# A change to a kernel

A Trainium2 kernel in raw Bass. Each change is traced through the code before it is run; then its result is given, and at the end why.

## The inputs

From the reference program:

~~~python
kernel_name = 'mk_seq_postln_d2_jaxref_r8_f47c53'
~~~

The reference program's inputs, by name, type and shape:

~~~text
L0_attn_x: float32 [8, 1024, 128]
L0_attn_proj_local: float32 [128, 128]
L0_attn_proj_global: float32 [128, 128]
L0_attn_Wl_in: float32 [384, 128]
L0_attn_bl_in: float32 [384]
L0_attn_Wl_out: float32 [128, 128]
L0_attn_bl_out: float32 [128]
L0_attn_Wg_in: float32 [384, 128]
L0_attn_bg_in: float32 [384]
L0_attn_Wg_out: float32 [128, 128]
L0_attn_bg_out: float32 [128]
L0_attn_fusion_w: float32 [2]
L0_attn_ln_gamma: float32 [128]
L0_attn_ln_beta: float32 [128]
L0_ffn_W_r: float32 [128, 128]
L0_ffn_W_k: float32 [128, 128]
L0_ffn_W_v: float32 [128, 128]
L0_ffn_mu_r: float32 [128]
L0_ffn_mu_k: float32 [128]
L1_attn_Wq: float32 [128, 128]
L1_attn_bq: float32 [128]
L1_attn_Wk: float32 [128, 128]
L1_attn_bk: float32 [128]
L1_attn_Wv: float32 [128, 128]
L1_attn_bv: float32 [128]
L1_attn_Wo: float32 [128, 128]
L1_attn_bo: float32 [128]
L1_ffn_w1_w: float32 [512, 128]
L1_ffn_w1_s: float32 [512]
L1_ffn_w2_w: float32 [512, 128]
L1_ffn_w2_s: float32 [512]
L1_ffn_h1_w: float32 [512, 512]
L1_ffn_h1_s: float32 [512]
L1_ffn_h2_w: float32 [512, 512]
L1_ffn_h2_s: float32 [512]
L1_ffn_w3_w: float32 [128, 512]
L1_ffn_w3_s: float32 [128]
~~~

## The kernel

This version passes the check below. Parts that the changes do not touch are left out, as marked.

~~~python
from contextlib import ExitStack
import numpy as np
import concourse.bass as bass
from concourse import mybir
F32 = mybir.dt.float32
BF16 = mybir.dt.bfloat16
F16 = mybir.dt.float16
I32 = mybir.dt.int32
F32R = mybir.dt.float32r
ALU = mybir.AluOpType
ACT = mybir.ActivationFunctionType
AX = mybir.AxisListType
P = 128
BATCH, SEQ = 8, 1024
TILES = BATCH * SEQ // P
UNITS = 2 * TILES
PER_BATCH = SEQ // P
HEADS, HD = 16, 8
RING = 4
J = 4
G = HEADS // J
HIDDEN = 512
HC = HIDDEN // P
GT = 4
GROUPS = TILES // GT
NE = HD + 1
EPS = 1e-5
EPS_LINEAR = 1e-6
VP = 3
NV = VP * HD + 1
SHIFT = 4.875
SPLIT = [(0, 6), (6, 11), (11, 16)]
W4_UP, W4_H1 = 0, 2 * HIDDEN
W4_H2 = W4_H1 + HC * HIDDEN
W4_DOWN = W4_H2 + HC * HIDDEN
W4_END = W4_DOWN + HC * P
C_ID, C_UT, C_LT, C_ONE, C_TRI = 0, P, 2 * P, 3 * P, 4 * P
C_MQ = C_TRI + P
C_MK = C_MQ + J
C_MM = C_MK + G
C_END = C_MM + HEADS
# ... lines 42 to 55 left out
def wait(eng, sem, value):
    if not isinstance(value, int) or value > 0:
        eng.wait_ge(sem, value)
class Chain:
    def __init__(self, eng, sem):
        self.eng, self.sem, self.base, self.k, self.past = eng, sem, 0, 0, 0
    def __call__(self, ins):
        self.k += 1
        ins.then_inc(self.sem, 1)
        self.eng.wait_ge(self.sem, self.past + (self.base + self.k))
    def before(self, passed, links):
        self.base, self.k = self.base + self.k, 0
        self.past = passed * links
    def after(self, passes, links):
        assert self.k == links, (self.k, links)
        self.base, self.k, self.past = self.base + links * passes, 0, 0
def there(t, count=TILES):
    return not isinstance(t, int) or 0 <= t < count
def windows(eng, steps, chain=None, links=0):
    for w in (-1, 0, 1):
        steps(w, w % 2)
    with eng.Fori(1, TILES // 2 - 1) as n:
        if chain:
            chain.before(n - 1, links)
        steps(2 * n, 0)
        steps(2 * n + 1, 1)
    if chain:
        chain.after(TILES // 2 - 2, links)
    for w in range(TILES - 2, TILES + 2):
        steps(w, w % 2)
def tile_of(X, t):
    return X[:, bass.ds(t, 1), :].rearrange("p a n -> p (a n)")
def build(nc, a, out):
    with ExitStack() as ctx:
        def sb(name, shape, dt=F32):
            return ctx.enter_context(nc.sbuf_tensor(name, shape, dt))
        def sem(name):
            return ctx.enter_context(nc.semaphore(name))
        psum = [ctx.enter_context(nc.psum_tensor(f"bank{i}", [P, 512], F32)) for i in range(8)]
        X = sb("X", [P, TILES, P])
        cst = sb("cst", [P, C_END])
        ident = cst[:, C_ID:C_ID + P]
        upper = cst[:, C_UT:C_UT + P]
        lower = cst[:, C_LT:C_LT + P]
        ones = cst[:, C_ONE:C_ONE + P]
# ... lines 101 to 105 left out
        loads = []
        def load(name, shape, src):
            t = sb(name, shape)
            loads.append((t[:], src))
            return t
# ... lines 111 to 122 left out
        wvT = load("wvT", [P, P], a["wvT"])
        mu = load("mu", [P, 2], a["mu"])
        wqkvT = sb("wqkvT", [P, 3, P])
        bqkv = sb("bqkv", [P, 3, P])
        for i, n in enumerate("qkv"):
            loads.append((wqkvT[:, i, :], a[f"lw{n}T"]))
            loads.append((bqkv[:, i, :], a[f"lb{n}"].partition_broadcast(P)))
        woT = load("woT", [P, P], a["lwoT"])
        bo = load("bo", [P, P], a["lbo"].partition_broadcast(P))
        w4 = sb("w4", [P, W4_END])
        w4h = sb("w4h", [P, W4_END], F32R)
        w4l = sb("w4l", [P, W4_END], F32R)
        low_any = sb("low_any", [P, 1])
        low_count = sb("low_count", [1, 1])
        for n, at, rows in (("w1T", W4_UP, P), ("w2T", W4_UP + HIDDEN, P), ("h1T", W4_H1, HIDDEN), ("h2T", W4_H2, HIDDEN)):
            cols = slice(at, at + rows // P * HIDDEN)
            loads.append((w4[:, cols].rearrange("p (c n) -> p c n", n=HIDDEN), a[n].rearrange("(c p) n -> p c n", p=P)))
        loads.append((w4[:, W4_DOWN:W4_END].rearrange("p (c n) -> p c n", n=P), a["w3T"].rearrange("(c p) n -> p c n", p=P)))
        scol = load("scol", [P, 4, HC], a["scol"])
        s3 = load("s3", [P, P], a["w3_s"].partition_broadcast(P))
        weights_in, x_in, consts_ready = sem("weights_in"), sem("x_in"), sem("consts_ready")
        setup_pe, setup_act, setup_dve = sem("setup_pe"), sem("setup_act"), sem("setup_dve")
        w4_high, w4_ready = sem("w4_high"), sem("w4_ready")
        low_counted, low_known = sem("low_counted"), sem("low_known")
        dve_own, pool_own, act_own = sem("dve_own"), sem("pool_own"), sem("act_own")
        stored = sem("stored")
# ... lines 149 to 155 left out
        omu = sb("omu", [P, 2])
        halfs = sb("halfs", [P, 2, HC])
        fb1 = sb("fb1", [P, P])
        st6 = sb("st6", [P, GT, 6])
        rs = sb("rs", [P, GT])
        mvp = [sb(f"mvp{i}", [P, GT, 2]) for i in range(2)]
        xg = sb("xg", [P, GT * P])
        zt = [sb(f"zt{i}", [P, GT, P]) for i in range(2)]
        own_stage = ctx.enter_context(ExitStack())
        def st(name, shape, dt=F32):
            return own_stage.enter_context(nc.sbuf_tensor(name, shape, dt))
# ... lines 167 to 177 left out
        probs = st("probs", [P, 2, G, J * P])
# ... lines 179 to 201 left out
        z_ready, z_stats, x1_ready = sem("z_ready"), sem("z_stats"), sem("x1_ready")
        PJ, M, S, OB, TR, Y = psum[0], psum[1:3], psum[3:5], psum[5], psum[6], psum[7]
# ... lines 204 to 206 left out
        tmp = [st(f"tmp{i}", [P, GT * P]) for i in range(2)]
        ka = st("ka", [P, GT * P])
        th = st("th", [P, GT * P])
        f_xg, f_tr, f_xs, f_mix, f_k, f_ka, f_r, f_th, f_v, f_z, f_stats, x2_ready = map(sem, (
            "f_xg", "f_tr", "f_xs", "f_mix", "f_k", "f_ka", "f_r", "f_th", "f_v", "f_z", "f_stats", "x2_ready"))
        own_stage.close()
        xg3 = [st(f"xg3{i}", [P, P]) for i in range(2)]
        xT3 = st("xT3", [P, P])
        qkv3 = [st(f"qkv3{i}", [P, 3, P]) for i in range(2)]
        va3 = [st(f"va3{i}", [P, HEADS, NE]) for i in range(4)]
        mn3 = st("mn3", [P, 2, P])
        ex3 = st("ex3", [P, 2, P])
        phi = [st(f"phi{i}", [P, 2, P]) for i in range(4)]
        kv = [st(f"kv{i}", [P, HEADS, NE, HD]) for i in range(2)]
        prod = st("prod", [P, HEADS, NE, HD])
        num = st("num", [P, HEADS, NE])
        rec3 = st("rec3", [P, HEADS])
        den3 = st("den3", [P, HEADS])
        o3 = st("o3", [P, P])
        oT3 = st("oT3", [P, P])
        z3 = [st(f"z3{i}", [P, P]) for i in range(2)]
        (l_xg, l_tr, l_xT, l_qkv, l_bias, l_min, l_exp, l_phi, l_kv, l_cum, l_read, l_yread, l_o, l_oT, l_oTs,
         l_y, l_z, l_stats, x3_ready) = map(sem, (
            "l_xg", "l_tr", "l_xT", "l_qkv", "l_bias", "l_min", "l_exp", "l_phi", "l_kv", "l_cum", "l_read", "l_yread",
            "l_o", "l_oT", "l_oTs", "l_y", "l_z", "l_stats", "x3_ready"))
        own_stage.close()
        xTh = st("xTh", [P, GT * P], F32R)
        xTl = st("xTl", [P, GT * P], F32R)
# ... lines 235 to 246 left out
        def _(sp):
# ... lines 248 to 250 left out
            for b in range(BATCH):
                ts = slice(b * PER_BATCH, (b + 1) * PER_BATCH)
                sp.dma_start(X[:, ts, :], x_tok[:, ts, :]).then_inc(x_in, 16)
            with sp.Fori(1, TILES) as w:
                sp.wait_ge(qkv_done, 2 * w)
                sp.dma_start(xTw[:], xT_win[:, bass.ds(w, 1), :].rearrange("p a n -> p (a n)")).then_inc(xT_in, 16)
            with sp.Fori(0, GROUPS) as g:
                sp.wait_ge(x4_ready, g + 1)
                sp.dma_start(out_tok[:, bass.ds(g * GT, GT), :], X[:, bass.ds(g * GT, GT), :]).then_inc(stored, 16)
            sp.wait_ge(stored, 16 * GROUPS)
        @block.tensor
        def _(pe):
# ... lines 263 to 279 left out
            def turn_max(u, b):
                pe.wait_ge(max_ready, u + 1)
                wait(pe, onT_ready, u - 2)
                pe.transpose(TR[:].bitcast(BF16)[:, 0:P], mx[b][:], ident_b[:]).then_inc(mT_done, 1)
# ... lines 284 to 292 left out
            def values(u, b, g):
                if g == 0:
                    wait(pe, o_read, u)
                    pe.wait_ge(v_ready, u + 1)
                pe.wait_ge(high_ready, G * u + g + 1)
                pe.wait_ge(lo_ready[g // 2], 2 * u + g % 2 + 1)
                for j in range(J):
                    h = G * g + j
                    cols = slice(j * P, (j + 1) * P)
                    pe.matmul(OB[:, h * NV:(h + 1) * NV], prh[:, b, g, cols], vs[b][:, h, :], start=True, stop=False)
                    mm = pe.matmul(OB[:, h * NV:(h + 1) * NV], prl[:, b, g, cols], vs[b][:, h, :], start=False, stop=True)
                if g == G - 1:
                    mm.then_inc(o_done, 1)
            def turn_out(u, b):
                pe.wait_ge(on_ready, u + 1)
                pe.wait_ge(mxT_ready, u + 3 if there(u + 2, UNITS) else UNITS)
                wait(pe, onT_ready, u)
                pe.transpose(TR[:, 0:P], on[b][:], ident).then_inc(oT_done, 1)
# ... lines 311 to 346 left out
                        values(u, b, 0)
                        values(u, b, 1)
            windows(pe, steps)
            pe.wait_ge(w4_ready, W4_END // HIDDEN + 1)
            pe.matmul(psum[7][:, 0:1], ones, low_any[:], start=True, stop=True).then_inc(low_counted, 1)
            K2, R2, V2, T2 = psum[0:4]
            pe.wait_ge(x1_ready, TILES)
            def turn_x2(g):
                pe.wait_ge(f_xg, g + 1)
                wait(pe, f_xs, g)
                for t in range(GT):
                    mm = pe.transpose(T2[:, t * P:(t + 1) * P], xg[:, t * P:(t + 1) * P], ident)
                mm.then_inc(f_tr, 1)
            def shift_ffn(g, ahead=True):
                pe.wait_ge(f_mix, g + 1)
                wait(pe, f_ka, g)
                pe.matmul(K2[:], wkT[:], xmix[1][:], start=True, stop=True).then_inc(f_k, 1)
                wait(pe, f_th, g)
                for t in range(GT):
                    mm = pe.matmul(R2[:, t * P:(t + 1) * P], xmix[0][:, t * P:(t + 1) * P], wrT[:], start=True, stop=True)
                mm.then_inc(f_r, 1)
                if ahead:
                    turn_x2(g + 1)
                pe.wait_ge(f_ka, g + 1)
                wait(pe, f_z, g)
                for t in range(GT):
                    mm = pe.matmul(V2[:, t * P:(t + 1) * P], ka[:, t * P:(t + 1) * P], wvT[:], start=True, stop=True)
                mm.then_inc(f_v, 1)
# ... lines 375 to 377 left out
                shift_ffn(2 * n + 1)
            shift_ffn(GROUPS - 2)
            shift_ffn(GROUPS - 1, ahead=False)
            XT, QKV, SUMS, OT, Y3 = psum[0], psum[1], psum[2:5], psum[5], psum[6]
            pe.wait_ge(x2_ready, GROUPS)
            def turn_x3(t, k):
                pe.wait_ge(l_xg, t + 1)
                wait(pe, l_xT, t)
                pe.transpose(XT[:, 0:P], xg3[k % 2][:], ident).then_inc(l_tr, 1)
            def project3(t):
                pe.wait_ge(l_xT, t + 1)
                wait(pe, l_bias, t)
                pe.matmul(QKV[:, 0:3 * P], xT3[:], wqkvT[:].rearrange("p c n -> p (c n)"),
                          start=True, stop=True).then_inc(l_qkv, 1)
            def sums(t, k, part, matrix, start):
                lo, hi = SPLIT[part]
                return pe.matmul(SUMS[part][:, 0:(hi - lo) * NE * HD], matrix,
                                 kv[k % 2][:, lo:hi].rearrange("p h e d -> p (h e d)"),
                                 start=start, stop=True, skip_group_check=True)
            def upto(t, k, part):
                if part == 0:
                    pe.wait_ge(l_kv, t + 1)
                wait(pe, l_read, 3 * (t - 1) + part + 1)
                sums(t, k, part, upper, start=k == 0).then_inc(l_cum, 1)
            def behind(t, k, part):
                pe.wait_ge(l_read, 3 * t + part + 1)
                sums(t, k, part, lower, start=False)
            def turn_o3(t):
                pe.wait_ge(l_o, t + 1)
                wait(pe, l_oTs, t)
                pe.transpose(OT[:, 0:P], o3[:], ident).then_inc(l_oT, 1)
            def out_project3(t):
                pe.wait_ge(l_oTs, t + 1)
                wait(pe, l_yread, t)
                pe.matmul(Y3[:, 0:P], oT3[:], woT[:], start=True, stop=True).then_inc(l_y, 1)
            def batch3(n):
                for k in range(PER_BATCH):
                    t = PER_BATCH * n + k
                    if there(t + 2):
                        turn_x3(t + 2, k)
                    upto(t, k, 0)
                    upto(t, k, 1)
                    if there(t + 2):
                        project3(t + 2)
                    upto(t, k, 2)
                    if there(t - 1):
                        turn_o3(t - 1)
                    if k < PER_BATCH - 1:
                        for part in range(3):
                            behind(t, k, part)
                    if there(t - 1):
                        out_project3(t - 1)
# ... lines 430 to 441 left out
            def products(bank, pairs, parts, turned=False, ready=None):
                for c, (w, x) in enumerate(pairs):
                    if ready:
                        pe.wait_ge(ready[0], ready[1] + (c + 1))
                    for n, (i, j) in enumerate(parts):
                        ab = (x[j], w[i]) if turned else (w[i], x[j])
                        mm = pe.matmul(bank, *ab, start=c == 0 and n == 0, stop=c == len(pairs) - 1 and n == len(parts) - 1)
                return mm
# ... lines 450 to 512 left out
        def _(act):
            act.wait_ge(setup_dve, 1)
            act.activation(fsm[:, 4:6], fsm[:, 2:4], ACT.Exp).then_inc(setup_act, 1)
            def exp_scores(u, b, g):
                act.wait_ge(s_done, G * u + g + 1)
                act.activation(probs[:, b, g, :], S[g % 2][:], ACT.Exp).then_inc(probs_ready, 1)
                act.activation(prh[:, b, g, :], S[g % 2][:], ACT.Exp).then_inc(high_ready, 1)
            def read_out(u, b):
                act.wait_ge(oT_done, u + 1)
                act.activation(onT[b][:], TR[:, 0:P], ACT.Copy).then_inc(onT_ready, 1)
# ... lines 523 to 539 left out
                    if there(u, UNITS):
                        exp_scores(u, b, 3)
            windows(act, steps)
            def split_w4(c):
                cols = slice(c * HIDDEN, (c + 1) * HIDDEN)
                act.activation(w4h[:, cols], w4[:, cols], ACT.Copy).then_inc(w4_high, 1)
            for c in range(W4_END // HIDDEN):
                split_w4(c)
            K2, R2, T2 = psum[0], psum[1], psum[3]
            own = Chain(act, act_own)
            act.wait_ge(x1_ready, TILES)
            def stage_x(g, turned, ready):
                wait(act, turned, g)
                act.activation(xg[:].rearrange("p (t n) -> p t n", t=GT), X[:, bass.ds(GT * g, GT), :], ACT.Copy).then_inc(ready, 1)
            def read_xT2(g, h):
                act.wait_ge(f_tr, g + 1)
                wait(act, f_mix, g - 1)
                if h:
                    act.activation(xs[1][:, 0:1], xs[0][:, GT * P:GT * P + 1], ACT.Copy)
                act.activation(xs[h][:, 1:1 + GT * P], T2[:], ACT.Copy).then_inc(f_xs, 1)
            def group2(g, h, ahead=True, further=True):
                act.wait_ge(f_k, g + 1)
                wait(act, f_v, g)
                own(act.activation(ka[:], K2[:], ACT.Relu))
                act.activation(ka[:], ka[:], ACT.Square).then_inc(f_ka, 1)
                if ahead:
                    read_xT2(g + 1, 1 - h)
                if further:
                    stage_x(g + 2, f_tr, f_xg)
                act.wait_ge(f_r, g + 1)
                wait(act, f_z, g)
                act.activation(th[:], R2[:], ACT.Tanh, scale=0.5).then_inc(f_th, 1)
            stage_x(0, f_tr, f_xg)
            read_xT2(0, 0)
            stage_x(1, f_tr, f_xg)
            group2(0, 0)
            group2(1, 1)
            with act.Fori(1, BATCH - 1) as n:
                own.before(n - 1, 2)
                group2(2 * n, 0)
                group2(2 * n + 1, 1)
            own.after(BATCH - 2, 2)
            group2(GROUPS - 2, 0, further=False)
            group2(GROUPS - 1, 1, ahead=False, further=False)
            XT, OT = psum[0], psum[5]
            act.wait_ge(x2_ready, GROUPS)
            def stage_x3(t, k):
                wait(act, l_tr, t - 1)
                act.activation(xg3[k % 2][:], tile_of(X, t), ACT.Copy).then_inc(l_xg, 1)
            def read_x3(t):
                act.wait_ge(l_tr, t + 1)
                wait(act, l_qkv, t)
                act.activation(xT3[:], XT[:, 0:P], ACT.Copy).then_inc(l_xT, 1)
            def exp3(t):
                act.wait_ge(l_min, t + 1)
                wait(act, l_phi, t)
                act.activation(ex3[:], mn3[:], ACT.Exp).then_inc(l_exp, 1)
            def read_o3(t):
                act.wait_ge(l_oT, t + 1)
                wait(act, l_y, t)
                act.activation(oT3[:], OT[:, 0:P], ACT.Copy).then_inc(l_oTs, 1)
            def batch3(n):
                for k in range(PER_BATCH):
                    t = PER_BATCH * n + k
                    if there(t + 2):
                        read_x3(t + 2)
                    if there(t + 3):
                        stage_x3(t + 3, k + 1)
                    if there(t + 2):
                        exp3(t + 2)
                    if there(t - 1):
                        read_o3(t - 1)
            stage_x3(0, 0)
            stage_x3(1, 1)
            read_x3(0)
            stage_x3(2, 0)
            exp3(0)
            read_x3(1)
            exp3(1)
            batch3(0)
            with act.Fori(1, BATCH - 1) as n:
                batch3(n)
# ... lines 622 to 625 left out
            def read_x4(g):
                act.wait_ge(g_tr, g + 1)
                act.activation(xTh[:], T4[:], ACT.Copy).then_inc(g_xTh, 1)
            def gate_tanh(g, o):
                act.wait_ge(g_u, HC * g + o + 1)
                wait(act, g_gate, HC * g + o - 1)
                act.activation(th4[o % 2][:], U4[o % 2][:], ACT.Tanh, scale=halfs[:, 0, o:o + 1]).then_inc(g_th, 1)
            def round_gated(g, o):
                act.wait_ge(g_gate, HC * g + o + 1)
                act.activation(hah[:, o, :], gated[o % 2][:], ACT.Copy).then_inc(g_hah, 1)
# ... lines 636 to 643 left out
            def split_other(split):
                return g_hc if split is g_hb else g_hb
# ... lines 646 to 683 left out
        def _(dve):
# ... lines 685 to 691 left out
            link(dve.tensor_reduce(fsm[:, 0:1], fw[:], AX.X, ALU.max))
            dve.tensor_scalar(fsm[:, 2:4], fw[:], fsm[:, 0:1], None, ALU.subtract).then_inc(setup_dve, 1)
            dve.tensor_copy(ident_b[:], ident)
            dve.tensor_copy(pick_b[:], cst[:, C_MM:C_END].unsqueeze(2).to_broadcast([P, HEADS, P]))
            dve.tensor_copy(tri_b[:], cst[:, C_TRI:C_TRI + P].unsqueeze(1).to_broadcast([P, J, P]))
            dve.tensor_scalar(omu[:], mu[:], -1.0, 1.0, ALU.mult, ALU.add)
            link(dve.tensor_tensor(halfs[:, 1, :], scol[:, 0, :], scol[:, 1, :], ALU.mult))
            dve.tensor_scalar(halfs[:, 0, :], scol[:, 0, :], 0.5, None, ALU.mult)
            link(dve.tensor_scalar(halfs[:, 1, :], halfs[:, 1, :], 0.5, None, ALU.mult))
            dve.wait_ge(setup_act, 1)
# ... lines 702 to 713 left out
            def over(mask, n):
                return cst[:, mask:mask + n].unsqueeze(2).to_broadcast([P, n, P])
            def copies(bank, n):
                return bank.unsqueeze(1).to_broadcast([P, n, P])
# ... lines 718 to 726 left out
            def reduce_max(u, b, j):
                dve.wait_ge(mq_done, J * u + j + 1)
                dve.tensor_reduce(m32[b][:, j, :], M[j % 2][:].rearrange("p (g k) -> p g k", g=G),
                                  AX.X, ALU.max, negate=True).then_inc(m_reduced, 1)
# ... lines 731 to 736 left out
            def low_part(u, b, g):
                dve.wait_ge(high_ready, G * u + g + 1)
                dve.tensor_tensor(prl[:, b, g, :], probs[:, b, g, :], prh[:, b, g, :], ALU.subtract).then_inc(lo_ready[1], 1)
            def read_max(u, b):
                dve.wait_ge(mT_done, u + 1)
                dve.tensor_copy(mxT[b][:], TR[:].bitcast(BF16)[:, 0:P]).then_inc(mxT_ready, 1)
# ... lines 743 to 789 left out
            LINKS = 4
            windows(dve, steps, link, LINKS)
            V2 = psum[2]
            def statistics(z, m, count, done):
                for t in range(count):
                    dve.bn_stats(st6[:, t, :], z[:, t, :])
                dve.drain()
                for t in range(count):
                    last = dve.bn_aggr(m[:, t, :], st6[:, t, :])
                last.then_inc(done, 1)
            def mix(g, h):
                dve.wait_ge(f_xs, g + 1)
                wait(dve, f_r, g)
                for i in range(2):
                    last = dve.tensor_scalar(tmp[i][:], xs[h][:, 0:GT * P], omu[:, i:i + 1], None, ALU.mult)
                link(last)
                for i in range(2):
                    last = dve.scalar_tensor_tensor(out=xmix[i][:], in0=xs[h][:, 1:1 + GT * P], scalar=mu[:, i:i + 1],
                                                    in1=tmp[i][:], op0=ALU.mult, op1=ALU.add)
                last.then_inc(f_mix, 1)
            def group2(g, h, ahead=True):
                if ahead:
                    mix(g + 1, 1 - h)
                dve.wait_ge(f_v, g + 1)
                dve.wait_ge(f_th, g + 1)
                wait(dve, x2_ready, g - 1)
                z = zt[h][:]
                dve.scalar_tensor_tensor(out=z.rearrange("p t n -> p (t n)"), in0=th[:], scalar=1.0, in1=V2[:],
                                         op0=ALU.add, op1=ALU.mult).then_inc(f_z, 1)
                dve.wait_ge(f_z, g + 1)
                link(dve.scalar_tensor_tensor(out=z, in0=z, scalar=0.5, in1=X[:, bass.ds(GT * g, GT), :],
                                              op0=ALU.mult, op1=ALU.add))
                statistics(z, mvp[h], GT, f_stats)
            for c in range(W4_END // HIDDEN):
                cols = slice(c * HIDDEN, (c + 1) * HIDDEN)
                dve.wait_ge(w4_high, c + 1)
                dve.tensor_tensor(w4l[:, cols], w4[:, cols], w4h[:, cols].bitcast(F32), ALU.subtract).then_inc(w4_ready, 1)
            dve.wait_ge(w4_ready, W4_END // HIDDEN)
            link(dve.tensor_scalar(w4[:], w4l[:].bitcast(F32), 0.0, None, ALU.not_equal))
            dve.tensor_reduce(low_any[:], w4[:], AX.X, ALU.max).then_inc(w4_ready, 1)
            dve.wait_ge(x1_ready, TILES)
            link(dve.memset(xs[0][:, 0:1], 0.0))
            dve.wait_ge(low_counted, 1)
            dve.tensor_copy(low_count[:], psum[7][0:1, 0:1]).then_inc(low_known, 1)
            mix(0, 0)
            group2(0, 0)
            group2(1, 1)
            LINKS = 4
            with dve.Fori(1, BATCH - 1) as n:
                link.before(n - 1, LINKS)
                group2(2 * n, 0)
                group2(2 * n + 1, 1)
            link.after(BATCH - 2, LINKS)
            group2(GROUPS - 2, 0)
            group2(GROUPS - 1, 1, ahead=False)
            QKV, SUMS, Y3 = psum[1], psum[2:5], psum[6]
            def features(t, k):
                dve.wait_ge(l_qkv, t + 1)
                wait(dve, l_kv, t - 3)
                i = k % 2
                dve.tensor_tensor(qkv3[i][:, 0:2, :], QKV[:, 0:2 * P].rearrange("p (c n) -> p c n", c=2),
                                  bqkv[:, 0:2, :], ALU.add)
                dve.tensor_tensor(va3[k % 4][:, :, 0:HD], QKV[:, 2 * P:3 * P].rearrange("p (h d) -> p h d", d=HD),
                                  bqkv[:, 2, :].rearrange("p (h d) -> p h d", d=HD), ALU.add).then_inc(l_bias, 1)
                dve.wait_ge(l_bias, t + 1)
                dve.tensor_scalar(mn3[:], qkv3[i][:, 0:2, :], 0.0, None, ALU.min).then_inc(l_min, 1)
            def elu(t, k):
                dve.wait_ge(l_exp, t + 1)
                dve.scalar_tensor_tensor(out=phi[k % 4][:], in0=qkv3[k % 2][:, 0:2, :], scalar=0.0, in1=ex3[:],
                                         op0=ALU.max, op1=ALU.add).then_inc(l_phi, 1)
            def attend(t, k, part):
                lo, hi = SPLIT[part]
                n = hi - lo
                dve.wait_ge(l_cum, 3 * t + part + 1)
                if part == 0:
                    dve.wait_ge(l_phi, t + 1)
                q = phi[k % 4][:, 0, lo * HD:hi * HD].rearrange("p (h d) -> p h d", d=HD)
                dve.tensor_tensor(prod[:, lo:hi], SUMS[part][:, 0:n * NE * HD].rearrange("p (h e d) -> p h e d", e=NE, d=HD),
                                  q.unsqueeze(2).to_broadcast([P, n, NE, HD]), ALU.mult).then_inc(l_read, 1)
            def quotient(t):
                dve.wait_ge(l_read, 3 * t + 3)
                link(dve.tensor_reduce(num[:], prod[:], AX.X, ALU.add))
                link(dve.tensor_scalar(den3[:].unsqueeze(2), num[:, :, HD:NE], EPS_LINEAR, None, ALU.add))
                link(dve.reciprocal(rec3[:], den3[:]))
                wait(dve, l_oT, t)
                dve.tensor_tensor(o3[:].rearrange("p (h d) -> p h d", d=HD), num[:, :, 0:HD],
                                  rec3[:].unsqueeze(2).to_broadcast([P, HEADS, HD]), ALU.mult).then_inc(l_o, 1)
            def residual3(t, k):
                dve.wait_ge(l_y, t + 1)
                wait(dve, x3_ready, t - 1)
                i = k % 2
                dve.tensor_tensor(z3[i][:], Y3[:, 0:P], bo[:], ALU.add).then_inc(l_yread, 1)
                dve.wait_ge(l_yread, t + 1)
                link(dve.tensor_tensor(z3[i][:], z3[i][:], tile_of(X, t), ALU.add))
                statistics(z3[i][:].unsqueeze(1), mvp[i], 1, l_stats)
            def batch3(n):
                for k in range(PER_BATCH):
                    t = PER_BATCH * n + k
                    attend(t, k, 0)
                    attend(t, k, 1)
                    if there(t + 2):
                        features(t + 2, k + 2)
                    attend(t, k, 2)
                    if there(t + 2):
                        elu(t + 2, k + 2)
                    quotient(t)
                    if there(t - 1):
                        residual3(t - 1, k - 1)
            dve.wait_ge(x2_ready, GROUPS)
            for i in range(4):
                link(dve.memset(va3[i][:], 1.0))
            for t in range(2):
                features(t, t)
                elu(t, t)
            batch3(0)
            LINKS = 4 * PER_BATCH
            with dve.Fori(1, BATCH - 1) as n:
                link.before(n - 1, LINKS)
                batch3(n)
# ... lines 909 to 912 left out
            def low_x(g):
                dve.wait_ge(g_xTh, g + 1)
                dve.tensor_tensor(xTl[:], T4[:], xTh[:].bitcast(F32), ALU.subtract).then_inc(g_xT, 1)
# ... lines 916 to 924 left out
            def low_hidden(g, o, high, low, done, ready):
                dve.wait_ge(done, HC * g + o + 1)
                dve.tensor_tensor(low[:, o, :], hid[o % 2][:], high[:, o, :].bitcast(F32), ALU.subtract).then_inc(ready, 1)
# ... lines 928 to 956 left out
            LINKS = HC
# ... lines 958 to 965 left out
        def _(pool):
# ... lines 967 to 969 left out
            def inverse_std(r, m, count):
                link(pool.tensor_tensor(r[:, 0:count].unsqueeze(2), m[:, 0:count, 1:2], eps[:, 0:count].unsqueeze(2), ALU.add))
                link(pool.tensor_tensor(r[:, 0:count], r[:, 0:count], half[:, 0:count], ALU.pow))
            def spread(col):
                return col.unsqueeze(2).to_broadcast([P, col.shape[1], P])
# ... lines 975 to 999 left out
            def low_part(u, b, g):
                pool.wait_ge(high_ready, G * u + g + 1)
                pool.tensor_tensor(prl[:, b, g, :], probs[:, b, g, :], prh[:, b, g, :], ALU.subtract).then_inc(lo_ready[0], 1)
# ... lines 1003 to 1012 left out
            LINKS = 2 * (7 + 2 * 3)
            windows(pool, steps, link, LINKS)
            def norm(stats, ready, n, z, m, first_tile, count):
                pool.wait_ge(stats, n + 1)
                inverse_std(rs, m, count)
                pool.tensor_tensor(z, z, spread(m[:, 0:count, 0]), ALU.subtract)
                pool.drain()
                pool.tensor_tensor(X[:, bass.ds(first_tile, count), :], z, spread(rs[:, 0:count]), ALU.mult).then_inc(ready, 1)
                pool.wait_ge(ready, n + 1)
# ... lines 1022 to 1025 left out
            link.after(BATCH, 4)
            def products(t, k):
                pool.wait_ge(l_phi, t + 1)
                wait(pool, l_y, 1 if isinstance(t, int) and t == 2 else t - 2)
                pool.tensor_tensor(kv[k % 2][:], va3[k % 4][:].unsqueeze(3).to_broadcast([P, HEADS, NE, HD]),
                                   phi[k % 4][:, 1, :].rearrange("p (h d) -> p h d", d=HD).unsqueeze(2)
                                   .to_broadcast([P, HEADS, NE, HD]), ALU.mult).then_inc(l_kv, 1)
            def batch3(n):
                for k in range(PER_BATCH):
                    t = PER_BATCH * n + k
                    if there(t + 1):
                        products(t + 1, k + 1)
                    if there(t - 1):
                        i = (k - 1) % 2
                        norm(l_stats, x3_ready, t - 1, z3[i][:].unsqueeze(1), mvp[i], t - 1, 1)
            products(0, 0)
            batch3(0)
            LINKS = 2 * PER_BATCH
            with pool.Fori(1, BATCH - 1) as n:
                link.before(n - 1, LINKS)
# ... lines 1046 to 1049 left out
            def low_gated(g):
                for o in range(HC):
                    pool.wait_ge(g_hah, HC * g + o + 1)
                    pool.tensor_tensor(hal[:, o, :], gated[o % 2][:], hah[:, o, :].bitcast(F32), ALU.subtract).then_inc(g_ha, 1)
# ... lines 1054 to 1060 left out
            LINKS = 2
# ... lines 1062 to 1067 left out
def kernel(**inputs):
# ... lines 1069 to 1094 left out
    dram = {n: nc.dram_tensor(f"in_{n}", t.shape, mybir.dt.from_np(t.dtype), kind="ExternalInput").ap()
            for n, t in arrays.items()}
    out = nc.dram_tensor("out_y", [BATCH * SEQ, P], F32, kind="ExternalOutput").ap()
# ... lines 1098 to 1101 left out
~~~

## The check

Each version is built for the chip and then run in the instruction-level simulator with its race detector on. The run must end, and the outputs must be finite and agree with the reference within bounds. A version can fail by a data race, a semaphore race, a deadlock, NaN or inf, wrong values, a read of memory that it has not written, or a refusal by the build. The simulator fills memory that was never written with NaN and refuses most reads of bytes that still belong to an earlier tile.

## Change 1, to the kernel above

~~~diff
--- before.py
+++ after.py
@@ -34,6 +34,7 @@
 W4_H2 = W4_H1 + HC * HIDDEN
 W4_DOWN = W4_H2 + HC * HIDDEN
 W4_END = W4_DOWN + HC * P
+PIECE = W4_END // BATCH
 C_ID, C_UT, C_LT, C_ONE, C_TRI = 0, P, 2 * P, 3 * P, 4 * P
 C_MQ = C_TRI + P
 C_MK = C_MQ + J
@@ -123,26 +124,26 @@
         wvT = load("wvT", [P, P], a["wvT"])
         mu = load("mu", [P, 2], a["mu"])
         wqkvT = sb("wqkvT", [P, 3, P])
-        bqkv = sb("bqkv", [P, 3, P])
+        bqkvo = sb("bqkvo", [P, 4, P])
         for i, n in enumerate("qkv"):
             loads.append((wqkvT[:, i, :], a[f"lw{n}T"]))
-            loads.append((bqkv[:, i, :], a[f"lb{n}"].partition_broadcast(P)))
+            loads.append((bqkvo[:, i, :], a[f"lb{n}"].partition_broadcast(P)))
         woT = load("woT", [P, P], a["lwoT"])
-        bo = load("bo", [P, P], a["lbo"].partition_broadcast(P))
-        w4 = sb("w4", [P, W4_END])
+        loads.append((bqkvo[:, 3, :], a["lbo"].partition_broadcast(P)))
+        b3 = sb("b3", [P, 4, P], BF16)
+        ones_b = sb("ones_b", [P, P], BF16)
+        upper_r = sb("upper_r", [P, P], F32R)
+        lower_r = sb("lower_r", [P, P], F32R)
         w4h = sb("w4h", [P, W4_END], F32R)
         w4l = sb("w4l", [P, W4_END], F32R)
-        low_any = sb("low_any", [P, 1])
+        low_any = sb("low_any", [P, BATCH])
+        low_sum = sb("low_sum", [P, 1])
         low_count = sb("low_count", [1, 1])
-        for n, at, rows in (("w1T", W4_UP, P), ("w2T", W4_UP + HIDDEN, P), ("h1T", W4_H1, HIDDEN), ("h2T", W4_H2, HIDDEN)):
-            cols = slice(at, at + rows // P * HIDDEN)
-            loads.append((w4[:, cols].rearrange("p (c n) -> p c n", n=HIDDEN), a[n].rearrange("(c p) n -> p c n", p=P)))
-        loads.append((w4[:, W4_DOWN:W4_END].rearrange("p (c n) -> p c n", n=P), a["w3T"].rearrange("(c p) n -> p c n", p=P)))
         scol = load("scol", [P, 4, HC], a["scol"])
         s3 = load("s3", [P, P], a["w3_s"].partition_broadcast(P))
         weights_in, x_in, consts_ready = sem("weights_in"), sem("x_in"), sem("consts_ready")
         setup_pe, setup_act, setup_dve = sem("setup_pe"), sem("setup_act"), sem("setup_dve")
-        w4_high, w4_ready = sem("w4_high"), sem("w4_ready")
+        w4_in, w4_high, w4_ready = sem("w4_in"), sem("w4_high"), sem("w4_ready")
         low_counted, low_known = sem("low_counted"), sem("low_known")
         dve_own, pool_own, act_own = sem("dve_own"), sem("pool_own"), sem("act_own")
         stored = sem("stored")
@@ -156,6 +157,7 @@
         omu = sb("omu", [P, 2])
         halfs = sb("halfs", [P, 2, HC])
         fb1 = sb("fb1", [P, P])
+        bsplit = sb("bsplit", [P, 4, P], BF16)
         st6 = sb("st6", [P, GT, 6])
         rs = sb("rs", [P, GT])
         mvp = [sb(f"mvp{i}", [P, GT, 2]) for i in range(2)]
@@ -207,17 +209,23 @@
         tmp = [st(f"tmp{i}", [P, GT * P]) for i in range(2)]
         ka = st("ka", [P, GT * P])
         th = st("th", [P, GT * P])
+        w4 = st("w4", [P, W4_END])
+        w4_loads = [(w4[:, W4_DOWN:W4_END].rearrange("p (c n) -> p c n", n=P), a["w3T"].rearrange("(c p) n -> p c n", p=P))]
+        for n, at, rows in (("w1T", W4_UP, P), ("w2T", W4_UP + HIDDEN, P), ("h1T", W4_H1, HIDDEN), ("h2T", W4_H2, HIDDEN)):
+            cols = slice(at, at + rows // P * HIDDEN)
+            w4_loads.append((w4[:, cols].rearrange("p (c n) -> p c n", n=HIDDEN), a[n].rearrange("(c p) n -> p c n", p=P)))
         f_xg, f_tr, f_xs, f_mix, f_k, f_ka, f_r, f_th, f_v, f_z, f_stats, x2_ready = map(sem, (
             "f_xg", "f_tr", "f_xs", "f_mix", "f_k", "f_ka", "f_r", "f_th", "f_v", "f_z", "f_stats", "x2_ready"))
         own_stage.close()
         xg3 = [st(f"xg3{i}", [P, P]) for i in range(2)]
         xT3 = st("xT3", [P, P])
-        qkv3 = [st(f"qkv3{i}", [P, 3, P]) for i in range(2)]
-        va3 = [st(f"va3{i}", [P, HEADS, NE]) for i in range(4)]
-        mn3 = st("mn3", [P, 2, P])
-        ex3 = st("ex3", [P, 2, P])
+        relu3 = [st(f"relu3{i}", [P, 2, P]) for i in range(2)]
+        ex3 = [st(f"ex3{i}", [P, 2, P]) for i in range(2)]
+        va3 = [st(f"va3{i}", [P, HEADS, NE]) for i in range(2)]
         phi = [st(f"phi{i}", [P, 2, P]) for i in range(4)]
         kv = [st(f"kv{i}", [P, HEADS, NE, HD]) for i in range(2)]
+        kvh = [st(f"kvh{i}", [P, HEADS, NE, HD], F32R) for i in range(2)]
+        kvl = [st(f"kvl{i}", [P, HEADS, NE, HD], F32R) for i in range(2)]
         prod = st("prod", [P, HEADS, NE, HD])
         num = st("num", [P, HEADS, NE])
         rec3 = st("rec3", [P, HEADS])
@@ -225,10 +233,10 @@
         o3 = st("o3", [P, P])
         oT3 = st("oT3", [P, P])
         z3 = [st(f"z3{i}", [P, P]) for i in range(2)]
-        (l_xg, l_tr, l_xT, l_qkv, l_bias, l_min, l_exp, l_phi, l_kv, l_cum, l_read, l_yread, l_o, l_oT, l_oTs,
-         l_y, l_z, l_stats, x3_ready) = map(sem, (
-            "l_xg", "l_tr", "l_xT", "l_qkv", "l_bias", "l_min", "l_exp", "l_phi", "l_kv", "l_cum", "l_read", "l_yread",
-            "l_o", "l_oT", "l_oTs", "l_y", "l_z", "l_stats", "x3_ready"))
+        (l_xg, l_tr, l_xT, l_qkv, l_qread, l_phi, l_kv, l_kvh, l_kvl, l_cum, l_ones,
+         l_read, l_yread, l_o, l_oT, l_oTs, l_y, l_z, l_stats, x3_ready) = map(sem, (
+            "l_xg", "l_tr", "l_xT", "l_qkv", "l_qread", "l_phi", "l_kv", "l_kvh", "l_kvl", "l_cum", "l_ones",
+            "l_read", "l_yread", "l_o", "l_oT", "l_oTs", "l_y", "l_z", "l_stats", "x3_ready"))
         own_stage.close()
         xTh = st("xTh", [P, GT * P], F32R)
         xTl = st("xTl", [P, GT * P], F32R)
@@ -254,6 +262,9 @@
             with sp.Fori(1, TILES) as w:
                 sp.wait_ge(qkv_done, 2 * w)
                 sp.dma_start(xTw[:], xT_win[:, bass.ds(w, 1), :].rearrange("p a n -> p (a n)")).then_inc(xT_in, 16)
+            sp.wait_ge(x1_ready, TILES)
+            for dst, src in w4_loads:
+                sp.dma_start(dst, src).then_inc(w4_in, 16)
             with sp.Fori(0, GROUPS) as g:
                 sp.wait_ge(x4_ready, g + 1)
                 sp.dma_start(out_tok[:, bass.ds(g * GT, GT), :], X[:, bass.ds(g * GT, GT), :]).then_inc(stored, 16)
@@ -347,8 +358,6 @@
                         values(u, b, 0)
                         values(u, b, 1)
             windows(pe, steps)
-            pe.wait_ge(w4_ready, W4_END // HIDDEN + 1)
-            pe.matmul(psum[7][:, 0:1], ones, low_any[:], start=True, stop=True).then_inc(low_counted, 1)
             K2, R2, V2, T2 = psum[0:4]
             pe.wait_ge(x1_ready, TILES)
             def turn_x2(g):
@@ -378,6 +387,8 @@
                 shift_ffn(2 * n + 1)
             shift_ffn(GROUPS - 2)
             shift_ffn(GROUPS - 1, ahead=False)
+            pe.wait_ge(w4_ready, BATCH + 1)
+            pe.matmul(psum[7][:, 0:1], ones, low_sum[:], start=True, stop=True).then_inc(low_counted, 1)
             XT, QKV, SUMS, OT, Y3 = psum[0], psum[1], psum[2:5], psum[5], psum[6]
             pe.wait_ge(x2_ready, GROUPS)
             def turn_x3(t, k):
@@ -386,22 +397,25 @@
                 pe.transpose(XT[:, 0:P], xg3[k % 2][:], ident).then_inc(l_tr, 1)
             def project3(t):
                 pe.wait_ge(l_xT, t + 1)
-                wait(pe, l_bias, t)
+                wait(pe, l_qread, t)
+                pe.matmul(QKV[:, 0:3 * P], ones_b[:], b3[:, 0:3, :].rearrange("p c n -> p (c n)"), start=True, stop=False)
                 pe.matmul(QKV[:, 0:3 * P], xT3[:], wqkvT[:].rearrange("p c n -> p (c n)"),
-                          start=True, stop=True).then_inc(l_qkv, 1)
-            def sums(t, k, part, matrix, start):
+                          start=False, stop=True).then_inc(l_qkv, 1)
+            def sums(k, part, matrix, start):
                 lo, hi = SPLIT[part]
-                return pe.matmul(SUMS[part][:, 0:(hi - lo) * NE * HD], matrix,
-                                 kv[k % 2][:, lo:hi].rearrange("p h e d -> p (h e d)"),
-                                 start=start, stop=True, skip_group_check=True)
+                for kvx in (kvh, kvl):
+                    mm = pe.matmul(SUMS[part][:, 0:(hi - lo) * NE * HD], matrix[:],
+                                   kvx[k % 2][:, lo:hi].rearrange("p h e d -> p (h e d)"),
+                                   start=start and kvx is kvh, stop=True, skip_group_check=True)
+                return mm
             def upto(t, k, part):
                 if part == 0:
-                    pe.wait_ge(l_kv, t + 1)
+                    pe.wait_ge(l_kvl, t + 1)
                 wait(pe, l_read, 3 * (t - 1) + part + 1)
-                sums(t, k, part, upper, start=k == 0).then_inc(l_cum, 1)
+                sums(k, part, upper_r, start=k == 0).then_inc(l_cum, 1)
             def behind(t, k, part):
                 pe.wait_ge(l_read, 3 * t + part + 1)
-                sums(t, k, part, lower, start=False)
+                sums(k, part, lower_r, start=False)
             def turn_o3(t):
                 pe.wait_ge(l_o, t + 1)
                 wait(pe, l_oTs, t)
@@ -409,7 +423,8 @@
             def out_project3(t):
                 pe.wait_ge(l_oTs, t + 1)
                 wait(pe, l_yread, t)
-                pe.matmul(Y3[:, 0:P], oT3[:], woT[:], start=True, stop=True).then_inc(l_y, 1)
+                pe.matmul(Y3[:, 0:P], ones_b[:], b3[:, 3, :], start=True, stop=False)
+                pe.matmul(Y3[:, 0:P], oT3[:], woT[:], start=False, stop=True).then_inc(l_y, 1)
             def batch3(n):
                 for k in range(PER_BATCH):
                     t = PER_BATCH * n + k
@@ -540,11 +555,6 @@
                     if there(u, UNITS):
                         exp_scores(u, b, 3)
             windows(act, steps)
-            def split_w4(c):
-                cols = slice(c * HIDDEN, (c + 1) * HIDDEN)
-                act.activation(w4h[:, cols], w4[:, cols], ACT.Copy).then_inc(w4_high, 1)
-            for c in range(W4_END // HIDDEN):
-                split_w4(c)
             K2, R2, T2 = psum[0], psum[1], psum[3]
             own = Chain(act, act_own)
             act.wait_ge(x1_ready, TILES)
@@ -569,20 +579,28 @@
                 act.wait_ge(f_r, g + 1)
                 wait(act, f_z, g)
                 act.activation(th[:], R2[:], ACT.Tanh, scale=0.5).then_inc(f_th, 1)
+            def split_w4(c):
+                cols = bass.ds(c * PIECE, PIECE)
+                act.activation(w4h[:, cols], w4[:, cols], ACT.Copy).then_inc(w4_high, 1)
             stage_x(0, f_tr, f_xg)
             read_xT2(0, 0)
             stage_x(1, f_tr, f_xg)
             group2(0, 0)
             group2(1, 1)
+            act.wait_ge(w4_in, 16 * len(w4_loads))
             with act.Fori(1, BATCH - 1) as n:
                 own.before(n - 1, 2)
                 group2(2 * n, 0)
+                split_w4(n - 1)
                 group2(2 * n + 1, 1)
             own.after(BATCH - 2, 2)
             group2(GROUPS - 2, 0, further=False)
+            split_w4(BATCH - 2)
+            split_w4(BATCH - 1)
             group2(GROUPS - 1, 1, ahead=False, further=False)
-            XT, OT = psum[0], psum[5]
+            XT, QKV, OT = psum[0], psum[1], psum[5]
             act.wait_ge(x2_ready, GROUPS)
+            act.wait_ge(low_known, 1)
             def stage_x3(t, k):
                 wait(act, l_tr, t - 1)
                 act.activation(xg3[k % 2][:], tile_of(X, t), ACT.Copy).then_inc(l_xg, 1)
@@ -590,10 +608,19 @@
                 act.wait_ge(l_tr, t + 1)
                 wait(act, l_qkv, t)
                 act.activation(xT3[:], XT[:, 0:P], ACT.Copy).then_inc(l_xT, 1)
-            def exp3(t):
-                act.wait_ge(l_min, t + 1)
-                wait(act, l_phi, t)
-                act.activation(ex3[:], mn3[:], ACT.Exp).then_inc(l_exp, 1)
+            def features(t, k):
+                act.wait_ge(l_qkv, t + 1)
+                wait(act, l_phi, t - 1)
+                wait(act, l_kv, t - 1)
+                qk = QKV[:, 0:2 * P].rearrange("p (c n) -> p c n", c=2)
+                act.activation(relu3[k % 2][:], qk, ACT.Relu)
+                act.activation(ex3[k % 2][:], qk, ACT.Exp)
+                act.activation(va3[k % 2][:, :, 0:HD], QKV[:, 2 * P:3 * P].rearrange("p (h d) -> p h d", d=HD),
+                               ACT.Copy).then_inc(l_qread, 1)
+            def round_kv(t, k):
+                act.wait_ge(l_kv, t + 1)
+                wait(act, l_cum, 3 * (t - 1) + 1)
+                act.activation(kvh[k % 2][:], kv[k % 2][:], ACT.Copy).then_inc(l_kvh, 1)
             def read_o3(t):
                 act.wait_ge(l_oT, t + 1)
                 wait(act, l_y, t)
@@ -601,21 +628,25 @@
             def batch3(n):
                 for k in range(PER_BATCH):
                     t = PER_BATCH * n + k
+                    if there(t + 1):
+                        round_kv(t + 1, k + 1)
                     if there(t + 2):
                         read_x3(t + 2)
                     if there(t + 3):
                         stage_x3(t + 3, k + 1)
-                    if there(t + 2):
-                        exp3(t + 2)
                     if there(t - 1):
                         read_o3(t - 1)
+                    if there(t + 2):
+                        features(t + 2, k + 2)
             stage_x3(0, 0)
             stage_x3(1, 1)
+            act.wait_ge(l_ones, 1)
             read_x3(0)
             stage_x3(2, 0)
-            exp3(0)
+            features(0, 0)
             read_x3(1)
-            exp3(1)
+            features(1, 1)
+            round_kv(0, 0)
             batch3(0)
             with act.Fori(1, BATCH - 1) as n:
                 batch3(n)
@@ -695,6 +726,18 @@
             dve.tensor_copy(pick_b[:], cst[:, C_MM:C_END].unsqueeze(2).to_broadcast([P, HEADS, P]))
             dve.tensor_copy(tri_b[:], cst[:, C_TRI:C_TRI + P].unsqueeze(1).to_broadcast([P, J, P]))
             dve.tensor_scalar(omu[:], mu[:], -1.0, 1.0, ALU.mult, ALU.add)
+            dve.tensor_copy(upper_r[:], upper)
+            dve.tensor_copy(lower_r[:], lower)
+            dve.memset(ones_b[:], 1.0)
+            link(dve.memset(b3[:], 0.0))
+            link(dve.tensor_copy(b3[0:1], bqkvo[0:1]))
+            bs, br = [probs[:, i, 0, :].rearrange("p (c n) -> p c n", n=P) for i in range(2)]
+            link(dve.tensor_copy(bsplit[:], bqkvo[:]))
+            link(dve.tensor_tensor(br, bqkvo[:], bsplit[:], ALU.subtract))
+            link(dve.tensor_copy(bsplit[:], br))
+            dve.tensor_copy(b3[32:33], bsplit[32:33])
+            link(dve.tensor_tensor(bs, br, bsplit[:], ALU.subtract))
+            dve.tensor_copy(b3[64:65], bs[64:65])
             link(dve.tensor_tensor(halfs[:, 1, :], scol[:, 0, :], scol[:, 1, :], ALU.mult))
             dve.tensor_scalar(halfs[:, 0, :], scol[:, 0, :], 0.5, None, ALU.mult)
             link(dve.tensor_scalar(halfs[:, 1, :], halfs[:, 1, :], 0.5, None, ALU.mult))
@@ -820,43 +863,40 @@
                 link(dve.scalar_tensor_tensor(out=z, in0=z, scalar=0.5, in1=X[:, bass.ds(GT * g, GT), :],
                                               op0=ALU.mult, op1=ALU.add))
                 statistics(z, mvp[h], GT, f_stats)
-            for c in range(W4_END // HIDDEN):
-                cols = slice(c * HIDDEN, (c + 1) * HIDDEN)
+            def low_w4(c):
+                cols = bass.ds(c * PIECE, PIECE)
                 dve.wait_ge(w4_high, c + 1)
-                dve.tensor_tensor(w4l[:, cols], w4[:, cols], w4h[:, cols].bitcast(F32), ALU.subtract).then_inc(w4_ready, 1)
-            dve.wait_ge(w4_ready, W4_END // HIDDEN)
-            link(dve.tensor_scalar(w4[:], w4l[:].bitcast(F32), 0.0, None, ALU.not_equal))
-            dve.tensor_reduce(low_any[:], w4[:], AX.X, ALU.max).then_inc(w4_ready, 1)
+                link(dve.tensor_tensor(w4l[:, cols], w4[:, cols], w4h[:, cols].bitcast(F32), ALU.subtract))
+                link(dve.tensor_scalar(w4[:, cols], w4l[:, cols].bitcast(F32), 0.0, None, ALU.not_equal))
+                dve.tensor_reduce(low_any[:, bass.ds(c, 1)], w4[:, cols], AX.X, ALU.max).then_inc(w4_ready, 1)
             dve.wait_ge(x1_ready, TILES)
             link(dve.memset(xs[0][:, 0:1], 0.0))
-            dve.wait_ge(low_counted, 1)
-            dve.tensor_copy(low_count[:], psum[7][0:1, 0:1]).then_inc(low_known, 1)
             mix(0, 0)
             group2(0, 0)
             group2(1, 1)
-            LINKS = 4
+            LINKS = 6
             with dve.Fori(1, BATCH - 1) as n:
                 link.before(n - 1, LINKS)
                 group2(2 * n, 0)
+                low_w4(n - 1)
                 group2(2 * n + 1, 1)
             link.after(BATCH - 2, LINKS)
             group2(GROUPS - 2, 0)
+            low_w4(BATCH - 2)
+            low_w4(BATCH - 1)
             group2(GROUPS - 1, 1, ahead=False)
-            QKV, SUMS, Y3 = psum[1], psum[2:5], psum[6]
-            def features(t, k):
-                dve.wait_ge(l_qkv, t + 1)
-                wait(dve, l_kv, t - 3)
-                i = k % 2
-                dve.tensor_tensor(qkv3[i][:, 0:2, :], QKV[:, 0:2 * P].rearrange("p (c n) -> p c n", c=2),
-                                  bqkv[:, 0:2, :], ALU.add)
-                dve.tensor_tensor(va3[k % 4][:, :, 0:HD], QKV[:, 2 * P:3 * P].rearrange("p (h d) -> p h d", d=HD),
-                                  bqkv[:, 2, :].rearrange("p (h d) -> p h d", d=HD), ALU.add).then_inc(l_bias, 1)
-                dve.wait_ge(l_bias, t + 1)
-                dve.tensor_scalar(mn3[:], qkv3[i][:, 0:2, :], 0.0, None, ALU.min).then_inc(l_min, 1)
+            dve.wait_ge(w4_ready, BATCH)
+            dve.tensor_reduce(low_sum[:], low_any[:], AX.X, ALU.max).then_inc(w4_ready, 1)
+            dve.wait_ge(low_counted, 1)
+            dve.tensor_copy(low_count[:], psum[7][0:1, 0:1]).then_inc(low_known, 1)
+            SUMS, Y3 = psum[2:5], psum[6]
             def elu(t, k):
-                dve.wait_ge(l_exp, t + 1)
-                dve.scalar_tensor_tensor(out=phi[k % 4][:], in0=qkv3[k % 2][:, 0:2, :], scalar=0.0, in1=ex3[:],
-                                         op0=ALU.max, op1=ALU.add).then_inc(l_phi, 1)
+                dve.wait_ge(l_qread, t + 1)
+                dve.scalar_tensor_tensor(out=phi[k % 4][:], in0=ex3[k % 2][:], scalar=1.0, in1=relu3[k % 2][:],
+                                         op0=ALU.min, op1=ALU.add).then_inc(l_phi, 1)
+            def low_kv(t, k):
+                dve.wait_ge(l_kvh, t + 1)
+                dve.tensor_tensor(kvl[k % 2][:], kv[k % 2][:], kvh[k % 2][:].bitcast(F32), ALU.subtract).then_inc(l_kvl, 1)
             def attend(t, k, part):
                 lo, hi = SPLIT[part]
                 n = hi - lo
@@ -878,31 +918,31 @@
                 dve.wait_ge(l_y, t + 1)
                 wait(dve, x3_ready, t - 1)
                 i = k % 2
-                dve.tensor_tensor(z3[i][:], Y3[:, 0:P], bo[:], ALU.add).then_inc(l_yread, 1)
+                dve.tensor_tensor(z3[i][:], Y3[:, 0:P], tile_of(X, t), ALU.add).then_inc(l_yread, 1)
                 dve.wait_ge(l_yread, t + 1)
-                link(dve.tensor_tensor(z3[i][:], z3[i][:], tile_of(X, t), ALU.add))
                 statistics(z3[i][:].unsqueeze(1), mvp[i], 1, l_stats)
             def batch3(n):
                 for k in range(PER_BATCH):
                     t = PER_BATCH * n + k
                     attend(t, k, 0)
                     attend(t, k, 1)
-                    if there(t + 2):
-                        features(t + 2, k + 2)
                     attend(t, k, 2)
+                    if there(t + 1):
+                        low_kv(t + 1, k + 1)
+                    quotient(t)
                     if there(t + 2):
                         elu(t + 2, k + 2)
-                    quotient(t)
                     if there(t - 1):
                         residual3(t - 1, k - 1)
             dve.wait_ge(x2_ready, GROUPS)
-            for i in range(4):
-                link(dve.memset(va3[i][:], 1.0))
-            for t in range(2):
-                features(t, t)
-                elu(t, t)
+            for i in range(2):
+                ins = dve.memset(va3[i][:], 1.0)
+            ins.then_inc(l_ones, 1)
+            elu(0, 0)
+            elu(1, 1)
+            low_kv(0, 0)
             batch3(0)
-            LINKS = 4 * PER_BATCH
+            LINKS = 3 * PER_BATCH
             with dve.Fori(1, BATCH - 1) as n:
                 link.before(n - 1, LINKS)
                 batch3(n)
@@ -1026,19 +1066,20 @@
             link.after(BATCH, 4)
             def products(t, k):
                 pool.wait_ge(l_phi, t + 1)
-                wait(pool, l_y, 1 if isinstance(t, int) and t == 2 else t - 2)
-                pool.tensor_tensor(kv[k % 2][:], va3[k % 4][:].unsqueeze(3).to_broadcast([P, HEADS, NE, HD]),
+                wait(pool, l_kvl, t - 1)
+                pool.tensor_tensor(kv[k % 2][:], va3[k % 2][:].unsqueeze(3).to_broadcast([P, HEADS, NE, HD]),
                                    phi[k % 4][:, 1, :].rearrange("p (h d) -> p h d", d=HD).unsqueeze(2)
                                    .to_broadcast([P, HEADS, NE, HD]), ALU.mult).then_inc(l_kv, 1)
             def batch3(n):
                 for k in range(PER_BATCH):
                     t = PER_BATCH * n + k
-                    if there(t + 1):
-                        products(t + 1, k + 1)
+                    if there(t + 2):
+                        products(t + 2, k + 2)
                     if there(t - 1):
                         i = (k - 1) % 2
                         norm(l_stats, x3_ready, t - 1, z3[i][:].unsqueeze(1), mvp[i], t - 1, 1)
             products(0, 0)
+            products(1, 1)
             batch3(0)
             LINKS = 2 * PER_BATCH
             with pool.Fori(1, BATCH - 1) as n:
~~~

### Trace

1. The diff, hunk by hunk.
 - `PIECE = W4_END // BATCH`.
 - `bqkvo` [P,4,P] replaces `bqkv` and `bo`. New: `b3`, `ones_b`, `upper_r`, `lower_r`, `bsplit`, `low_sum`, `low_any` [P,8], and semaphore `w4_in`.
 - `w4` moves into stage 2, with its own `w4_loads`.
 - Stage 3: `relu3`, two `ex3`, two `va3`, `kvh`, `kvl`; new semaphores `l_qread`, `l_kvh`, `l_kvl`, `l_ones`.
 - SP loads `w4` after `x1_ready`.
 - PE: the count matmul on psum[7] moves behind the FFN; bias matmuls join `project3` and `out_project3`; `sums` becomes two F32R matmuls.
 - ACT: `split_w4` per piece inside stage 2; `features` and `round_kv` replace `exp3`.
 - DVE: bias split in setup with `probs` as scratch, `low_w4`, new `elu`, `low_kv`, shorter `residual3`.
 - Pool: `products` runs two tiles ahead and waits on `l_kvl`.

2. Piece arithmetic. W4_H1 = 1024, W4_H2 = 3072, W4_DOWN = 5120, W4_END = 5632. PIECE = 704 and 8·704 = 5632, so no column is lost. The loop n = 1..6 gives c = 0..5, then 6 and 7 follow, on both ACT and DVE.

3. Does the late DMA hit live stage-1 bytes? SP waits `x1_ready, TILES`, the threshold at which PE, ACT and DVE enter stage 2. The stage-1 buffers `probs`, `prh` and `prl` feed z and then X before that increment. ACT waits `w4_in, 16 * len(w4_loads)` = 80, the full total of five DMAs. The Trainium skill's DMA page says that intermediate counts prove nothing; here only the full total is used. DVE touches `w4` only after `w4_high >= c+1`, an ACT increment behind that wait.

4. `low_w4` writes `w4[:, cols]` after ACT's copy of those columns completed. The subtraction and comparison are linked, and the reduction increments `w4_ready`. DVE waits 8, writes `low_sum`, making 9; PE waits `BATCH + 1` = 9. Psum[7] is outside stage 2's banks 0..3 and stage 3's 0..6. DVE reads it after `low_counted`. ACT waits `low_known` before writing `xg3` over old stage-2 bytes. Pool's first stage-3 write follows `l_phi`, behind DVE's own work. The stage change is ordered.

5. Chain counts. Stage 2: each `group2` has one link plus one in `mix`, so two groups give 4; `low_w4` adds 2, giving `LINKS = 6`. Stage 3: `quotient` has 3, `residual3` now 0, so 3·8 = 24 = `3 * PER_BATCH`. ACT's `own` stays at 2, Pool's `norm` at 2. The asserts hold.

6. Bias setup. `b3` is zeroed under a link, then row 0 takes bf16(b). `bsplit` = bf16(b), `br` = b − `bsplit`, then `bsplit` = bf16(`br`) feeds row 32, and `bs` = `br` − `bsplit` feeds row 64. Each read of a fresh result is behind a link. `ones_b` sums all 128 rows, so three bf16 parts reproduce b. Starts 0, 32, 64 are quadrant starts. The scratch `probs[:, i, 0, :]` has 512 fp32 = 4·128. Could ACT's exponentials overtake it? ACT waits `s_done`, which hangs on scores and DVE's maxima, issued after setup with later links in between. The exact scores lines are left out, but printed `mxT_ready` is DVE's. The wait for loaded weights is in DVE's opening lines, left out; the old setup already read `scol` and `mu`, which are in the same list.

7. PSUM groups. The bias matmul has `start=True, stop=False`, the data one `start=False`; both cover identical columns, 384 or 128. `project3` waits `l_qread, t` before the first of them. In `sums`, start is set only for `kvh` at k = 0. The `kvl` matmul and later tiles then add where the bits are set, as the PSUM page of the Trainium skill states. Widths 6·72 = 432 and 5·72 = 360 fit one bank. Both operands are F32R, written as such by DVE copy, ACT and DVE; 0/1 matrices are exact and high plus low keeps precision.

8. Reuse of `kvh` and `kvl`. At t = 1, `round_kv(2)` writes slot 0, last used by tile 0. It waits `l_cum >= 4`, i.e. `upto(1,0)`. PE issued `behind(0,*)` before that, and the tensor page has matmuls completing in program order. `upto(1,0)` also waited `l_kvl >= 2`, so DVE's read of slot 0 in `low_kv(0)` is past. At a batch end, k = 7, the next `upto(t+1,0)` still follows all `upto(t,*)`. `low_kv(2)` inherits the order through `l_kvh >= 3`.

9. Reuse of `kv`, `va3`, `relu3`, `ex3`, `phi`. `products(2)` waits `l_kvl >= 1`, and `low_kv(0)` waited `l_kvh >= 1`: both readers of `kv[0]` are done. `features(2)` waits `l_phi >= 1` and `l_kv >= 1`: `elu(0)` and `products(0)` are done. `elu(4)` overwrites `phi[0]`; its `l_qread >= 5` comes from `features(4)`, which waited `l_kv >= 3`. The ones column of `va3` comes from the memsets; ACT waits `l_ones` first, and `features` leaves column HD alone. ACT is strict FIFO, so `l_qread` on its last copy covers the two before.

10. Can the first trips stall? DVE memsets, `l_ones`. ACT reads x, features 0 and 1; DVE elu 0 and 1; Pool products 0 and 1; ACT `round_kv(0)` on `l_kv >= 1`; DVE `low_kv(0)`; PE `upto(0,0)`. PE's prologue is left out but unchanged, and previously also supplied projections 0 and 1. At t = 0 ACT needs `l_kv >= 2`, `l_cum >= 1`, both available, then reads tile 2 so PE can project it. DVE attends, gets `l_kvh >= 2`, does the quotient, then `elu(2)` on `l_qread >= 3`.

11. Middle trip t = 1: `round_kv(2)` needs `l_kv >= 3`, from Pool's `products(2)`, which waits for `elu(2)` in DVE's previous trip. PE's `project3(3)` follows ACT's `read_x3(3)`. `read_o3(0)` needs `turn_o3(0)`, which waits only on `l_o >= 1` and precedes `features(3)`'s consumers. `elu(3)` then releases Pool before `norm(0)`; `residual3(0)` comes after `elu(3)` and needs no later norm. At t = 3, `residual3(2)` needs `x3_ready >= 1`, already given. Last trip t = 63: no t+1 or t+2 work, all guarded by `there`. No cycle appears.

12. Algebra: min(exp x, 1) + relu x is x + 1 above zero and exp x below, the old value. Bias now enters through Y3 before X is added; `l_yread` is awaited before statistics. Overflow of exp would need x near 88, not expected after a norm.

13. Space: persistent memory drops 22528 bytes of `w4` against about 3.5 KiB added. Stage 3 grows about 16 KiB, stage 2 by 22528. Net growth is at most about 3 KiB in one stage, and printed stage 1 (`probs` 16 KiB plus `prh`, `prl`) is already large.

14. Weighing: nothing found fails on any schedule. The riskiest new access is ACT's overwrite of `kvh` while PE may still use it for `behind`. It is closed by `wait(act, l_cum, 3 * (t - 1) + 1)` with PE's in-order completion. The forecast is a pass, with residual risk in left-out lines.

Verdict before the run: it passes the check (chance of passing: 85 in 100).

### Result

The version passed the check.

## Why change 1 passed

A near version deadlocked:

~~~text
DeadlockException: Deadlock detected!
simulate(): machine quiescent with 11 timeline(s) still parked — deadlock:
  Core 0: PE waits for ACT, ACT waits for PE.
  The program has branches, so an instruction said to be still to come may never run.
  Core 0: PE is stuck at I-1558 (EventSemaphore, just before kernel.py:401): l_xT (Sem157) is 3 and must be >= 4. ACT I-4252 (Activation, kernel.py:610) would add 1, but comes 2 instructions after I-4249, where ACT is stuck; 20 more instructions would add to it.
[cut]
~~~

From that version to this one:

~~~diff
--- before.py
+++ after.py
@@ -620,5 +620,5 @@
             def round_kv(t, k):
                 act.wait_ge(l_kv, t + 1)
-                wait(act, l_y, 1 if isinstance(t, int) and t == 2 else t - 2)
+                wait(act, l_cum, 3 * (t - 1) + 1)
                 act.activation(kvh[k % 2][:], kv[k % 2][:], ACT.Copy).then_inc(l_kvh, 1)
             def read_o3(t):
~~~

The rule comes from the code: ACT must not wait in `round_kv` for something PE issues only after a matmul that needs ACT's later work.

At t = 1, ACT runs `round_kv(2)` and then `read_x3(3)`. PE runs `upto(1, …)` parts 0 and 1, then `project3(3)`, then part 2, `turn_o3(0)`, the `behind` sums and `out_project3(0)`. The printed wait is `l_cum >= 3 * (2 - 1) + 1 = 4`. `upto(1,0)` meets it, and PE issues that before `project3(3)`, so ACT gets through to raise `l_xT` to 4.

The same wait protects `kvh[0]`. `behind(0, …)` was issued before `upto(1,0)`, and the Trainium skill's TensorE page has matmuls completing in program order.

The near version waited for `l_y >= 1` when t = 2. Only `out_project3(0)` gives that, after `project3(3)`. Its message fits: PE is stuck with `l_xT` "is 3 and must be >= 4", and the ACT increment that would help comes 2 instructions after I-4249, where ACT is stuck. The printed text does not name ACT's semaphore, but it says that ACT waits for PE. Of the waits on PE in `round_kv(2)` and `read_x3(3)`, `l_tr >= 4` and `l_qkv >= 3` are raised by PE before it stops at `project3(3)`, which leaves `l_y >= 1`, the only line that differs. The pass shows the new wait in the simulator only; a chip was not run.

The trace in hindsight. The forecast was right. Steps 8, 10 and 11 decided it: 8 for reuse of `kvh`, 10 and 11 for progress, with `l_cum >= 4` at `round_kv(2)` supplied by `upto(1,0)`. Step 11 checks progress without spelling out that `upto(1,0)` precedes `project3(3)` on PE; the near version deadlocked because the increment it awaited, that of `out_project3(0)`, comes after `project3(3)`. Step 3 rests on left-out lines for Pool's entry to stage 2, step 6 for DVE's opening wait and the scores order, and step 10 for PE's prologue. Step 12's bound on exp is a guess. The pass settles these for the simulator and these inputs, as it does the space estimate in step 13.

To carry over. When a buffer-reuse wait is placed early in one engine's trip, check that the awaited increment is issued by the other engine before any instruction of its that needs this engine's later work, and also after the buffer's last reader.
